# A change to a kernel

A Trainium2 kernel in Tile for eight cores. Each change is traced through the code before it is run; then its result is given, and at the end why.

## The inputs

From the reference program:

~~~python
kernel_name = 'mk_adaln_ffn_d1_seqx_r2_54912a'
_drawn_inputs = setup_float32
def setup_float32(seed: int=0):
    np.random.seed(seed)
    _w = jnp.asarray
    def _rec_inputs():
        import jax
        import jax.numpy as jnp
        _rk = jax.random.key(0)
        x = -7.109e-05 + 0.9999 * jax.random.normal(jax.random.fold_in(_rk, 1), (8, 512, 512), jnp.float32)
        _lenS = 512 - jax.random.randint(jax.random.fold_in(_rk, 7), (8,), 0, max(1, 512 // 4) + 1, jnp.int32)
        _lenS2 = 512 - jax.random.randint(jax.random.fold_in(_rk, 8), (8,), 0, max(1, 512 // 4) + 1, jnp.int32)
        cond_512 = 0.0061147 + 1.02565 * jax.random.normal(jax.random.fold_in(_rk, 11), (8, 256), jnp.float32)
        return (x, cond_512)
    x, cond_512 = _rec_inputs()
    def _L0_cond_setup():
        import jax, jax.numpy as jnp
        import numpy as np
        W_DIM = 256
        CLAMP = 256.0
        key = jax.random.key(0)
        ks = jax.random.split(key, 6)
        B, L, C = (8, 4096, 512)
        return {'x': jax.random.normal(ks[0], (B, L, C), dtype=jnp.float32), 'w': jax.random.normal(ks[1], (B, W_DIM), dtype=jnp.float32), 'weight': jax.random.normal(ks[2], (C, C), dtype=jnp.float32), 'bias': jax.random.normal(ks[3], (C,), dtype=jnp.float32), 'affine_w': jax.random.normal(ks[4], (C, W_DIM), dtype=jnp.float32), 'affine_b': jnp.ones((C,), dtype=jnp.float32)}
    _L0_cond_all = _L0_cond_setup()
    _L0_cond_in = {k: v for k, v in _L0_cond_all.items() if k in ('weight', 'bias', 'affine_w', 'affine_b')}
    del _L0_cond_all
    def _L0_ffn_setup():
        import jax, jax.numpy as jnp
        import numpy as np
        from math import ceil
        CAPACITY_FACTOR = 2.0
        MIN_CAPACITY = 4
        key = jax.random.key(0)
        ks = jax.random.split(key, 4)
        B, S, D, Di, E = (4, 1024, 512, 2048, 8)
        x = jax.random.normal(ks[0], (B, S, D), dtype=jnp.float32)
        Wr = jax.random.normal(ks[1], (D, E), dtype=jnp.float32) * D ** (-0.5)
        W1 = jax.random.normal(ks[2], (E, D, Di), dtype=jnp.float32) * D ** (-0.5)
        b1 = jnp.zeros((E, Di), dtype=jnp.float32)
        W2 = jax.random.normal(ks[3], (E, Di, D), dtype=jnp.float32) * Di ** (-0.5)
        b2 = jnp.zeros((E, D), dtype=jnp.float32)
        return {'x': x, 'Wr': Wr, 'W1': W1, 'b1': b1, 'W2': W2, 'b2': b2}
    _L0_ffn_all = _L0_ffn_setup()
    _L0_ffn_in = {k: v for k, v in _L0_ffn_all.items() if k in ('Wr', 'W1', 'b1', 'W2', 'b2')}
    del _L0_ffn_all
    return {'x': x, 'cond_512': cond_512, 'L0_cond_weight': _L0_cond_in['weight'], 'L0_cond_bias': _L0_cond_in['bias'], 'L0_cond_affine_w': _L0_cond_in['affine_w'], 'L0_cond_affine_b': _L0_cond_in['affine_b'], 'L0_ffn_Wr': _L0_ffn_in['Wr'], 'L0_ffn_W1': _L0_ffn_in['W1'], 'L0_ffn_b1': _L0_ffn_in['b1'], 'L0_ffn_W2': _L0_ffn_in['W2'], 'L0_ffn_b2': _L0_ffn_in['b2']}
def setup_float32(seed=0):
    import zlib
    import numpy as np
    out = dict(_drawn_inputs(seed))
    spreads = {'L0_cond_affine_b': (1.0, 0.2), 'L0_ffn_b1': (0.0, 0.272), 'L0_ffn_b2': (0.0, 0.1)}
    factors = {}
    for name, (base, spread) in spreads.items():
        noise = np.random.default_rng([zlib.crc32(name.encode()), seed]).standard_normal(out[name].shape)
        drawn = base * np.exp(spread * noise) if base else spread * noise
        out[name] = jnp.asarray(drawn.astype(out[name].dtype))
    for name, factor in factors.items():
        out[name] = (out[name] * factor).astype(out[name].dtype)
    return out
def setup_inputs():
    return {k: jnp.asarray(v).astype(jnp.bfloat16) for k, v in setup_float32(0).items()}
~~~

## The kernel

This version passes the check below.

~~~python
import numpy as np
from concourse import mybir
import concourse.bass as bass
from concourse.libnrt import PhysicalAddress, get_dma_mask_from_physical, logical_to_physical_core_id
RG = [list(range(8))]
BF = mybir.dt.bfloat16
F16 = mybir.dt.float16
F32 = mybir.dt.float32
I16 = mybir.dt.int16
U32 = mybir.dt.uint32
ALU = mybir.AluOpType
ACT = mybir.ActivationFunctionType
AX = mybir.AxisListType
AXES = ("core_a", "core_b", "hbm")
PIECES = ((0, 128), (128, 128), (256, 128), (384, 128))
ROUNDS = 5
BITS = 4
def input_shard_spec():
    return {
        "x": (AXES, None, None),
        "cond_512": (AXES, None),
        "L0_ffn_W1": (AXES, None, None),
        "L0_ffn_b1": (AXES, None),
        "L0_ffn_W2": (AXES, None, None),
        "L0_ffn_b2": (AXES, None),
    }
def _pack(cols):
    out, off, o = [], {}, 0
    for n, a in cols.items():
        off[n] = (o, a.shape[1])
        o += a.shape[1]
        out.append(a)
    return np.concatenate(out, 1), off
def _consts():
    p = np.arange(128)
    f = {}
    f["ident"] = np.eye(128)
    f["rk"] = np.stack([(p % 16 + 1) * 2.0 ** (-BITS * (i + 1)) for i in range(ROUNDS)], 1)
    h = {}
    h["tri"] = (p[:, None] < p[None, :]) - 8192.0 * np.eye(128)
    h["ones"] = np.ones((128, 128))
    r = np.zeros((128, 16))
    r[p, p % 16] = 1.0
    h["r16"] = r
    fi = np.arange(32)
    h["row"] = p[:, None] * 4 + (fi % 4)[None, :] + 512 * (fi // 4)[None, :] - 2048
    jc = np.tile(np.repeat(np.arange(8) * 128 - 8192, 32), (128, 1))
    return _pack(f), _pack(h), jc.astype(np.int16)
def rows_to_owners(cc, sems, dense, rcv):
    n = 4 // len(rcv)
    rows = dense[:].rearrange("(s p t) d -> s p t d", s=8, p=128)
    for q, r in enumerate(rcv):
        inc = cc.remote_dma_broadcast_einops(
            r.rearrange("p s t d -> p s (t d)"),
            rows[:, :, q * n : (q + 1) * n, :].rearrange("s p t d -> s p (t d)"),
            remote_sem=sems[q], rearrange="R S p f -> S p R f",
        )
        cc.wait_inc(sems[q], inc, acquire=[r])
def to_rank0(tc, cc, sems, sent, fin, oall, order):
    for arm in tc.SwitchCoreId([mybir.EngineType.Pool]):
        rank = arm.logical % 8
        chip = [logical_to_physical_core_id(arm.logical - rank + r, arm.node_id_4, trn_type="TRN2") for r in range(8)]
        reach = [get_dma_mask_from_physical(src, chip[0]) for src in chip]
        masks = [sum(1 << e for e in [e for e in range(16) if m >> e & 1][:8]) for m in reach]
        pa = PhysicalAddress.from_phys(chip[0])
        if rank == 0:
            for q in order:
                cc.wait_inc(sems[q], sum(bin(m).count("1") for m in masks[1:]), acquire=[oall[q][:, 1:]])
        else:
            for q in order:
                cc.remote_dma(
                    oall[q][:, rank], fin[:, 2 * q : 2 * q + 2, :], remote_sem=sems[q], pid=pa.pnc, routing_id=pa.rid,
                    dma_engine_mask=masks[rank], local_sem=sent,
                )
            cc.wait_inc(
                sent, len(order) * bin(masks[rank]).count("1"),
                acquire_for_writing=[fin[:, 2 * q : 2 * q + 2, :] for q in order],
            )
def kernel(tc, ins, outs):
    nc = tc.nc
    out = outs[0]
    (cf_np, cf_off), (ch_np, ch_off), jc_np = _consts()
    cf_d = nc.inline_tensor(cf_np.astype(np.float32), name="constf")
    ch_d = nc.inline_tensor(ch_np.astype(np.float16), name="consth")
    jc_d = nc.inline_tensor(jc_np, name="constj")
    with (
        tc.sbuf_pool(name="sb", bufs=1) as sb,
        tc.tile_pool(name="dr", bufs=1, space=bass.MemoryType.DRAM) as dr,
    ):
        frctx = tc.tile_pool(name="fr", bufs=1)
        fr = frctx.__enter__()
        psctx = tc.tile_pool(name="ps", bufs=2, space=bass.MemoryType.PSUM)
        ps = psctx.__enter__()
        aff = fr.tile([128, 4, 256], BF, name="aff")
        condb = fr.tile([128, 256], BF, name="condb")
        affb = fr.tile([128, 4], BF, name="affb")
        wn = fr.tile([128, 4, 512], BF, name="wn")
        xn = sb.tile([128, 4, 512], BF, name="xn")
        cb = sb.tile([128, 128], BF, name="cb")
        ch = fr.tile([128, ch_np.shape[1]], F16, name="ch")
        cf = fr.tile([128, cf_np.shape[1]], F32, name="cf")
        jc = fr.tile([128, 256], I16, name="jc")
        bcol = sb.tile([128, 4], BF, name="bcol")
        wr = sb.tile([128, 4, 8], BF, name="wr")
        w1 = sb.tile([128, 4, 2048], BF, name="w1", tag="w1rcv")
        w2 = sb.tile([128, 16, 512], BF, name="w2")
        b1 = sb.tile([128, 16], BF, name="b1")
        b2 = sb.tile([128, 512], BF, name="b2")
        def CB(n):
            return cb[:]
        def CH(n):
            o, w = ch_off[n]
            return ch[:, o : o + w]
        def CF(n):
            o, w = cf_off[n]
            return cf[:, o : o + w]
        w1v = ins["L0_ffn_W1"][0].rearrange("(t p) c -> p t c", p=128)
        with nc.allow_non_contiguous_dma(reason="small column loads"):
            affv = ins["L0_cond_affine_w"].rearrange("(t p) c -> p t c", p=128)
            wnv = ins["L0_cond_weight"].rearrange("(t p) c -> p t c", p=128)
            xnv = ins["x"][0].rearrange("(t p) c -> p t c", p=128)
            nc.sync.dma_start(out=condb[:], in_=ins["cond_512"][0:1, :].to_broadcast([128, 256]))
            for h in range(2):
                nc.sync.dma_start(out=aff[:, 2 * h : 2 * h + 2, :], in_=affv[:, 2 * h : 2 * h + 2, :])
            for h in range(2):
                nc.sync.dma_start(out=wn[:, :, h * 256 : h * 256 + 256], in_=wnv[:, :, h * 256 : h * 256 + 256])
                if h == 0:
                    nc.sync.dma_start(out=affb[:], in_=ins["L0_cond_affine_b"].rearrange("(t p) -> p t", p=128))
            for h in range(2):
                nc.sync.dma_start(out=xn[:, :, h * 256 : h * 256 + 256], in_=xnv[:, :, h * 256 : h * 256 + 256])
            nc.sync.dma_start(out=wr[:], in_=ins["L0_ffn_Wr"].rearrange("(t p) e -> p t e", p=128))
            nc.sync.dma_start(out=bcol[:], in_=ins["L0_cond_bias"].rearrange("(t p) -> p t", p=128))
            nc.sync.dma_start(out=cf[:], in_=cf_d[:])
            nc.sync.dma_start(out=ch[:], in_=ch_d[:])
            nc.sync.dma_start(out=jc[:], in_=jc_d[:])
            nc.sync.dma_start(out=b1[:], in_=ins["L0_ffn_b1"][0].rearrange("(t p) -> p t", p=128))
            nc.sync.dma_start(out=b2[:], in_=ins["L0_ffn_b2"][0:1, :].to_broadcast([128, 512]))
            nc.sync.dma_start(out=w1[:, :, 0:1024], in_=w1v[:, :, 0:1024])
        def warm_pe(n, acc):
            for _ in range(n):
                nc.tensor.matmul(acc[:], CB("ident"), xn[:, 0, :], start=True, stop=True)
        man0 = tc.manual_schedule(
            engines={mybir.EngineType.PE, mybir.EngineType.DVE, mybir.EngineType.Activation}
        )
        man0.__enter__()
        dz = fr.tile([128, 512], BF, name="dz")
        nc.vector.memset(dz[:], 0.0)
        mhalf = fr.tile([128, 4], F32, name="mhalf")
        nc.vector.memset(mhalf[:], -0.5)
        ones = fr.tile([128, 128], F32, name="ones")
        nc.vector.memset(ones[:], 1.0)
        eps = fr.tile([1, 4], F32, name="eps")
        nc.vector.memset(eps[:], 1e-8)
        diag = fr.tile([128, 128], I16, name="diag")
        nc.gpsimd.iota(diag[:], pattern=[[1, 128]], base=0, channel_multiplier=-1)
        nc.vector.tensor_scalar(out=cb[:], in0=diag[:], scalar1=0, scalar2=None, op0=ALU.is_equal)
        warm = fr.tile([128, 1], F32, name="warm")
        nc.scalar.activation(out=warm[:], in_=mhalf[:, 0:1], func=ACT.Exp)
        def spin(n, tag, bufs):
            pz = ps.tile([128, 512], F32, name="pz", tag=tag, bufs=bufs)
            for _ in range(n):
                nc.tensor.matmul(pz[:], dz[:, 0:128], dz[:], start=True, stop=True)
        spin(8, "tp", 2)
        sacc = fr.tile([128, 4], F32, name="sacc")
        jst = fr.tile([128, 4, 256], BF, name="jst")
        for c in range(4):
            nc.vector.scalar_tensor_tensor(
                out=jst[:, c, :], in0=aff[:, c, :], scalar=1.0, in1=condb[:], op0=ALU.mult, op1=ALU.mult,
                accum_out=sacc[:, c : c + 1],
            )
        sty = sb.tile([128, 4], F32, name="sty")
        nc.vector.scalar_tensor_tensor(
            out=sty[:], in0=sacc[:], scalar=1.0 / 16.0, in1=affb[:], op0=ALU.mult, op1=ALU.add
        )
        biasf = sb.tile([128, 4], F32, name="biasf")
        nc.gpsimd.tensor_copy(out=biasf[:], in_=bcol[:])
        b1f = sb.tile([128, 16], F32, name="b1f")
        nc.gpsimd.tensor_copy(out=b1f[:], in_=b1[:])
        nwr = fr.tile([128, 4, 8], BF, name="nwr")
        nc.gpsimd.tensor_scalar(out=nwr[:], in0=wr[:], scalar1=-1.0, scalar2=None, op0=ALU.mult)
        wT = fr.tile([128, 4, 512], BF, name="wT")
        xT = fr.tile([128, 4, 512], BF, name="xT")
        sq = fr.tile([128, 4, 512], F32, name="sq")
        pw_ = [None] * 4
        pss = ps.tile([128, 4], F32, name="pss", tag="sm")
        pl = ps.tile([128, 4, 24], F32, name="pl", tag="sm")
        def w_tr(c):
            pw_[c] = ps.tile([128, 512], BF, name=f"pwt{c}", tag="mm", bufs=4)
            for o in range(4):
                nc.tensor.transpose(pw_[c][:, o * 128 : (o + 1) * 128], wn[:, o, c * 128 : (c + 1) * 128], CB("ident"))
        def w_ev(c):
            nc.vector.tensor_scalar(
                out=wT[:, c, :], in0=pw_[c][:], scalar1=sty[:, c : c + 1], scalar2=None, op0=ALU.mult
            )
        def w_sq(c):
            nc.scalar.activation(out=sq[:, c, :], in_=pw_[c][:], func=ACT.Square, scale=sty[:, c : c + 1])
        def x_tr(c):
            pt = ps.tile([128, 512], BF, name="pt", tag="tp")
            for t in range(4):
                nc.tensor.transpose(pt[:, t * 128 : (t + 1) * 128], xn[:, t, c * 128 : (c + 1) * 128], CB("ident"))
            if c == 0:
                nc.vector.tensor_copy(out=xT[:, c, :], in_=pt[:])
            else:
                nc.scalar.copy(out=xT[:, c, :], in_=pt[:])
        def ss_mm(src, last):
            for o in range(4):
                nc.tensor.matmul(
                    pss[:, o : o + 1], src[:, o * 128 : (o + 1) * 128], ones[:, 0:1], start=False, stop=(last and o == 3)
                )
        py = [None] * 4
        def y_mm(o, cs):
            if py[o] is None:
                py[o] = ps.tile([128, 512], F32, name=f"py{o}", tag="mm", bufs=4)
            for c in cs:
                nc.tensor.matmul(py[o][:], wT[:, c, o * 128 : (o + 1) * 128], xT[:, c, :], start=(c == 0), stop=(c == 3))
        for c in range(4):
            w_tr(c)
            if c == 1:
                nc.tensor.matmul(pss[:], ones[0:1, :], eps[:], start=True, stop=False)
        for c in range(4):
            w_sq(c)
        w_ev(0)
        w_ev(1)
        x_tr(0)
        x_tr(1)
        ss_mm(sq[:, 0, :], False)
        s12 = fr.tile([128, 512], F32, name="s12")
        s123 = fr.tile([128, 512], F32, name="s123")
        nc.vector.tensor_tensor(out=s12[:], in0=sq[:, 1, :], in1=sq[:, 2, :], op=ALU.add)
        nc.vector.tensor_tensor(out=s123[:], in0=s12[:], in1=sq[:, 3, :], op=ALU.add)
        w_ev(2)
        w_ev(3)
        x_tr(2)
        y_mm(0, (0,))
        y_mm(1, (0,))
        x_tr(3)
        ss_mm(s123, True)
        dco = sb.tile([128, 4], F32, name="dco")
        ss = fr.tile([128, 4], F32, name="ss")
        nc.vector.tensor_copy(out=ss[:], in_=pss[:])
        nc.gpsimd.tensor_tensor(out=dco[:], in0=ss[:], in1=mhalf[:], op=ALU.pow)
        for c in (1, 2, 3):
            y_mm(0, (c,))
            y_mm(1, (c,))
        wd = fr.tile([128, 4, 2, 8], BF, name="wd")
        wdf = fr.tile([128, 4, 8], F32, name="wdf")
        dbc = dco[:].unsqueeze(2).to_broadcast([128, 4, 8])
        nc.vector.tensor_tensor(out=wd[:, :, 0], in0=wr[:], in1=dbc, op=ALU.mult)
        nc.vector.tensor_tensor(out=wdf[:], in0=wr[:], in1=dbc, op=ALU.mult)
        nc.vector.tensor_tensor(out=wd[:, :, 1], in0=wdf[:], in1=wd[:, :, 0], op=ALU.subtract)
        zb = fr.tile([128, 4, 512], BF, name="zb")
        yT = fr.tile([128, 4, 512], BF, name="yT")
        exc = fr.tile([128, 3, 512], BF, name="exc")
        def z_ev(o):
            nc.scalar.activation(
                out=zb[:, o, :], in_=py[o][:], func=ACT.Identity, scale=dco[:, o : o + 1], bias=biasf[:, o : o + 1]
            )
        def clip(o):
            nc.vector.tensor_scalar(
                out=yT[:, o, :], in0=zb[:, o, :], scalar1=256.0, scalar2=-256.0, op0=ALU.min, op1=ALU.max
            )
            if o < 3:
                nc.vector.tensor_tensor(out=exc[:, o, :], in0=yT[:, o, :], in1=zb[:, o, :], op=ALU.subtract)
        def pe_mm(src, w, o, last=False):
            for t in range(4):
                nc.tensor.matmul(
                    pl[:, t, 0:8], src[:, o, t * 128 : (t + 1) * 128], w[:, o, :], start=False, stop=(last and t == 3)
                )
        pA = ps.tile([128, 4, 16], F32, name="pA", tag="sm")
        nc.tensor.matmul(
            pl[:].rearrange("p t k -> p (t k)"), dz[:, 0:128], dz[:, 0:96], start=True, stop=False
        )
        for o in range(4):
            nc.tensor.matmul(
                pl[:, :, 0:8], bcol[:, o : o + 1].to_broadcast([128, 128]),
                wr[:, o : o + 1, :].to_broadcast([128, 4, 8]), start=False, stop=False,
            )
        y_mm(2, range(4))
        z_ev(0)
        z_ev(1)
        clip(0)
        for c in range(4):
            for o in range(4):
                nc.tensor.matmul(
                    pA[:, c, :], wn[:, o, c * 128 : (c + 1) * 128], wd[:, o].rearrange("p k e -> p (k e)"),
                    start=(o == 0), stop=(o == 3),
                )
        y_mm(3, range(4))
        af = fr.tile([128, 4, 8], F32, name="af")
        A = fr.tile([128, 4, 3, 8], BF, name="A")
        sbc = sty[:].unsqueeze(2).to_broadcast([128, 4, 8])
        clip(1)
        nc.vector.tensor_tensor(out=A[:, :, 0], in0=pA[:, :, 0:8], in1=sbc, op=ALU.mult)
        nc.vector.tensor_tensor(out=af[:], in0=pA[:, :, 0:8], in1=sbc, op=ALU.mult)
        nc.vector.tensor_tensor(out=A[:, :, 2], in0=pA[:, :, 8:16], in1=sbc, op=ALU.mult)
        nc.vector.tensor_tensor(out=A[:, :, 1], in0=af[:], in1=A[:, :, 0], op=ALU.subtract)
        z_ev(2)
        clip(2)
        z_ev(3)
        pe_mm(exc, wr, 0)
        pe_mm(exc, wr, 1)
        for c in range(4):
            for t in range(4):
                nc.tensor.matmul(
                    pl[:, t, :], xT[:, c, t * 128 : (t + 1) * 128], A[:, c].rearrange("p k e -> p (k e)"),
                    start=False, stop=False,
                )
        pe_mm(exc, wr, 2)
        clip(3)
        pe_mm(zb, nwr, 3)
        pe_mm(yT, wr, 3, last=True)
        lg = fr.tile([128, 4, 8], F32, name="lg")
        mx = fr.tile([128, 4], F32, name="mx")
        ex = fr.tile([128, 4, 8], F32, name="ex")
        sm = fr.tile([128, 4], F32, name="sm_")
        sc = sb.tile([128, 8, 4], F32, name="sc")
        sown = sb.tile([128, 8, 4], F32, name="sown")
        yr = fr.tile([128, 4, 512], BF, name="yr")
        def yr_tr(t):
            pt = ps.tile([128, 512], BF, name="pt", tag="mm", bufs=4)
            for o in range(4):
                nc.tensor.transpose(pt[:, o * 128 : (o + 1) * 128], yT[:, o, t * 128 : (t + 1) * 128], CB("ident"))
            return pt
        nc.vector.tensor_reduce(
            out=lg[:], in_=pl[:].rearrange("p t (k e) -> p t e k", e=8), axis=AX.X, op=ALU.add
        )
        nc.vector.tensor_reduce(out=mx[:], in_=lg[:], axis=AX.X, op=ALU.max)
        nc.vector.tensor_tensor(out=lg[:], in0=lg[:], in1=mx[:].unsqueeze(2).to_broadcast([128, 4, 8]), op=ALU.subtract)
        nc.scalar.activation(out=ex[:], in_=lg[:], func=ACT.Exp)
        nc.vector.tensor_reduce(out=sm[:], in_=ex[:], axis=AX.X, op=ALU.add)
        nc.vector.reciprocal(out=sm[:], in_=sm[:])
        nc.vector.tensor_tensor(
            out=sc[:].rearrange("p e t -> p t e"), in0=ex[:], in1=sm[:].unsqueeze(2).to_broadcast([128, 4, 8]), op=ALU.mult
        )
        nc.scalar.copy(out=yr[:, 0, :], in_=yr_tr(0)[:])
        nc.scalar.copy(out=yr[:, 1, :], in_=yr_tr(1)[:])
        nc.vector.tensor_copy(out=yr[:, 2, :], in_=yr_tr(2)[:])
        nc.vector.tensor_copy(out=yr[:, 3, :], in_=yr_tr(3)[:])
        spin(3, "tp", 2)
        iot = fr.tile([128, 128, 32], I16, name="iot")
        nc.gpsimd.iota(iot[:], pattern=[[1, 128], [0, 32]], base=0, channel_multiplier=0)
        yall = dr.tile([4096, 512], BF, name="yall")
        with tc.collective(replica_groups=RG, shared_outs=[sown[:], yall[:]], sems=2, stream="a") as cc:
            inc = cc.remote_dma_broadcast_einops(
                sown[:], sc[:], remote_sem=cc.sems[0], rearrange="R p S t -> S p R t"
            )
            cc.wait_inc(cc.sems[0], inc, acquire=[sown[:]])
            inc = cc.remote_dma_broadcast_einops(
                yall[:].rearrange("(r p t) d -> r p (t d)", r=8, p=128), yr[:].rearrange("p t d -> p (t d)"),
                remote_sem=cc.sems[1], repeat="R p f -> S R p f",
            )
            cc.wait_inc(cc.sems[1], inc, acquire=[yall[:]])
        stab = dr.tile([4096, 1], F32, name="stab")
        with nc.allow_non_contiguous_dma(reason="four scores at a time"):
            nc.sync.dma_start(out=stab[:].rearrange("(b p t) o -> p b (t o)", b=8, p=128), in_=sown[:])
        nc.sync.dma_start(out=w1[:, :, 1024:2048], in_=w1v[:, :, 1024:2048])
        sv = sown[:].rearrange("p r t -> p (r t)")
        pr = ps.tile([128, 4, 128], F32, name="pr", tag="mm", bufs=4)
        so = sown[:].rearrange("p b t -> p t b")
        for th_ in range(2):
            srp = fr.tile([128, 2, 8, 16], F32, name=f"srp{th_}")
            src = so[:, 2 * th_ : 2 * th_ + 2].unsqueeze(3).to_broadcast([128, 2, 8, 16])
            if th_ == 0:
                nc.vector.tensor_copy(out=srp[:], in_=src)
            else:
                nc.scalar.copy(out=srp[:], in_=src)
            for t in range(2):
                nc.tensor.transpose(pr[:, th_ * 2 + t, :], srp[:, t].rearrange("p g r -> p (g r)"), CF("ident"))
        prf = pr[:].rearrange("p a b -> p (a b)")
        pw = ps.tile([128, 512], F32, name="pw", tag="mm", bufs=4)
        RK = CF("rk")
        th = RK[:, 0:1]
        lo = None
        lork = RK[:, 1:2]
        for i in range(ROUNDS):
            cnt = sb.tile([128, 1], F16, name="cnt", tag="cnt", bufs=2)
            jk = fr.tile([128, 512], BF, name="jk")
            nc.vector.tensor_scalar(
                out=jk[:], in0=prf, scalar1=th, scalar2=0.0, op0=ALU.is_ge, op1=ALU.add, accum_out=cnt[:]
            )
            if i > 0:
                lo2 = sb.tile([128, 1], F32, name=f"lo{i}")
                if lo is None:
                    nc.vector.tensor_scalar(out=lo2[:], in0=n[:], scalar1=step, scalar2=None, op0=ALU.mult)
                else:
                    nc.vector.tensor_scalar(out=lo2[:], in0=n[:], scalar1=step, scalar2=lo, op0=ALU.mult, op1=ALU.add)
                lo = lo2[:]
                lk = sb.tile([128, 1], F32, name=f"lk{i}")
                nxt = RK[:, i + 1 : i + 2] if i < ROUNDS - 1 else 2.0 ** (-BITS * ROUNDS)
                nc.vector.tensor_scalar(out=lk[:], in0=lo, scalar1=nxt, scalar2=None, op0=ALU.add)
                lork = lk[:]
            pc = ps.tile([128, 16], F32, name="pc", tag="sm")
            nc.tensor.matmul(pc[:], cnt[:].to_broadcast([128, 128]), CH("r16"), start=True, stop=True)
            warm_pe(3, pw)
            n = sb.tile([128, 1], F32, name=f"n{i}")
            jn = fr.tile([128, 16], F32, name="jn")
            nc.vector.tensor_scalar(
                out=jn[:], in0=pc[:], scalar1=1023.5, scalar2=0.0, op0=ALU.is_ge, op1=ALU.add, accum_out=n[:]
            )
            step = 2.0 ** (-BITS * (i + 1))
            th2 = sb.tile([128, 1], F32, name=f"th{i}")
            nc.vector.tensor_scalar(out=th2[:], in0=n[:], scalar1=step, scalar2=lork, op0=ALU.mult, op1=ALU.add)
            th = th2[:]
        lo2 = sb.tile([128, 1], F32, name="lo_last")
        nc.vector.tensor_scalar(out=lo2[:], in0=n[:], scalar1=step, scalar2=lo, op0=ALU.mult, op1=ALU.add)
        lo = lo2[:]
        mk = fr.tile([128, 64], F16, name="mk")
        nc.vector.tensor_scalar(out=mk[:, 0:32], in0=sv, scalar1=th, scalar2=None, op0=ALU.is_ge)
        nc.vector.scalar_tensor_tensor(
            out=mk[:, 32:64], in0=sv, scalar=lo, in1=mk[:, 0:32], op0=ALU.is_ge, op1=ALU.subtract
        )
        ptot = ps.tile([128, 64], F32, name="ptot", tag="sm")
        ptri = ps.tile([128, 64], F32, name="ptri", tag="sm")
        nc.tensor.matmul(ptot[:], CH("ones"), mk[:], start=True, stop=True)
        nc.tensor.matmul(ptri[:], CH("tri"), mk[:], start=True, stop=True)
        warm_pe(9, pw)
        scn = fr.tile([128, 65], F32, name="scn")
        nc.vector.memset(scn[:, 0:1], 0.0)
        nc.vector.tensor_tensor_scan(
            out=scn[:, 1:65], data0=ptot[:], data1=mk[:], initial=0.0, op0=ALU.add, op1=ALU.bypass
        )
        pos = fr.tile([128, 64], F32, name="pos")
        nc.vector.tensor_tensor(out=pos[:], in0=ptri[:], in1=scn[:, 0:64], op=ALU.add)
        posi = fr.tile([128, 32], I16, name="posi")
        nc.vector.tensor_tensor(out=posi[:], in0=pos[:, 0:32], in1=pos[:, 32:64], op=ALU.min)
        plo = fr.tile([128, 32], I16, name="plo")
        phi = fr.tile([128, 32], I16, name="phi")
        nc.vector.tensor_scalar(out=plo[:], in0=posi[:], scalar1=127, scalar2=None, op0=ALU.bitwise_and)
        nc.vector.tensor_scalar(out=phi[:], in0=posi[:], scalar1=-128, scalar2=None, op0=ALU.bitwise_and)
        ob = fr.tile([128, 8, 32], F16, name="ob")
        obr = fr.tile([128, 8, 32], F16, name="obr")
        oa = fr.tile([128, 128, 32], F16, name="oa")
        pi = ps.tile([128, 8], F32, name="pi", tag="sm")
        def lo_onehot(f0, f1):
            nc.vector.tensor_tensor(
                out=oa[:, :, f0:f1], in0=iot[:, :, f0:f1],
                in1=plo[:, f0:f1].unsqueeze(1).to_broadcast([128, 128, f1 - f0]), op=ALU.is_equal,
            )
        nc.vector.tensor_tensor(
            out=ob[:], in0=jc[:].rearrange("p (j f) -> p j f", f=32),
            in1=phi[:].unsqueeze(1).to_broadcast([128, 8, 32]), op=ALU.is_equal,
        )
        for f0, f1 in ((0, 12), (12, 22), (22, 28), (28, 32)):
            lo_onehot(f0, f1)
            if f0 == 0:
                nc.vector.tensor_tensor(
                    out=obr[:], in0=ob[:], in1=CH("row").unsqueeze(1).to_broadcast([128, 8, 32]), op=ALU.mult
                )
            for f in range(f0, f1):
                nc.tensor.matmul(pi[:], oa[:, :, f], obr[:, :, f], start=(f == 0), stop=(f == 31))
            if f0 == 0:
                warm_pe(1, pw)
        idx = sb.tile([128, 8], U32, name="idx")
        nc.vector.tensor_scalar(out=idx[:], in0=pi[:], scalar1=2048.0, scalar2=None, op0=ALU.add)
        warm_pe(9, pw)
        man0.__exit__(None, None, None)
        psctx.__exit__(None, None, None)
        frctx.__exit__(None, None, None)
        with (
            tc.tile_pool(name="ps2", bufs=2, space=bass.MemoryType.PSUM, reuse_waits="tile") as ps,
            tc.tile_pool(name="lt", bufs=1, reuse_waits="tile") as lt,
        ):
            man = tc.manual_schedule(
                engines={mybir.EngineType.Pool, mybir.EngineType.PE, mybir.EngineType.DVE}
            )
            man.__enter__()
            ysT = sb.tile([128, 4, 1024], BF, name="ysT")
            hT = lt.tile([128, 16, 1024], BF, name="hT")
            ysels = []
            for j in range(8):
                ysel = sb.tile([128, 512], BF, name=f"ysel{j}")
                ysels.append(ysel)
                nc.gpsimd.indirect_dma_start(
                    out=ysel[:], out_offset=None, in_=yall[:, :],
                    in_offset=bass.IndirectOffsetOnAxis(ap=idx[:, j : j + 1], axis=0),
                )
            G = sb.tile([128, 8], F32, name="G")
            for j in range(8):
                nc.gpsimd.indirect_dma_start(
                    out=G[:, j : j + 1], out_offset=None, in_=stab[:, :],
                    in_offset=bass.IndirectOffsetOnAxis(ap=idx[:, j : j + 1], axis=0),
                )
            def rows_t(j):
                pt = ps.tile([128, 512], BF, name="pt2", tag="tp2")
                for d in range(4):
                    nc.tensor.transpose(
                        pt[:, d * 128 : (d + 1) * 128], ysels[j][:, d * 128 : (d + 1) * 128], CB("ident")
                    )
                nc.vector.tensor_copy(
                    out=ysT[:, :, j * 128 : (j + 1) * 128], in_=pt[:].rearrange("p (d s) -> p d s", d=4)
                )
            def ffn1(s0, sn, m):
                ph = ps.tile([128, 512], F32, name="ph", tag="mm2", bufs=6)
                for d in range(4):
                    nc.tensor.matmul(
                        ph[:, 0:sn], w1[:, d, m * 128 : (m + 1) * 128], ysT[:, d, s0 : s0 + sn],
                        start=(d == 0), stop=(d == 3),
                    )
                nc.scalar.activation(
                    out=hT[:, m, s0 : s0 + sn], in_=ph[:, 0:sn], func=ACT.Gelu, bias=b1f[:, m : m + 1]
                )
            rows_t(0)
            for m in range(16):
                ffn1(0, 128, m)
                if m in (2, 6, 10):
                    rows_t({2: 1, 6: 2, 10: 3}[m])
            for m in range(16):
                ffn1(128, 384, m)
                if m < 4:
                    rows_t(4 + m)
            nc.gpsimd.tensor_copy(out=w2[:, 0, 0:1], in_=ysels[7][:, 0:1])
            nc.sync.dma_start(out=w2[:], in_=ins["L0_ffn_W2"][0].rearrange("(t p) c -> p t c", p=128))
            zero = sb.tile([128, 512], BF, name="zero")
            nc.gpsimd.tensor_copy(out=zero[:, 0:1], in_=ysels[7][:, 0:1])
            nc.gpsimd.memset(zero[:], 0.0)
            dense = [dr.tile([4096, n], BF, name=f"dense{i}") for i, (_, n) in enumerate(PIECES)]
            for i, (_, n) in enumerate(PIECES):
                nc.sync.dma_start(
                    out=dense[i][:].rearrange("(p a b) d -> p a (b d)", p=128, b=512 // n),
                    in_=zero[:].unsqueeze(1).to_broadcast([128, 32 * n // 512, 512]),
                )
            oall = [[lt.tile([128, 8, 2, 256], BF, name=f"oall{h}_{q}") for q in range(2)] for h in range(2)]
            for o in oall[0] + oall[1]:
                nc.gpsimd.memset(o[:], 0.0)
            for m in range(16):
                ffn1(512, 512, m)
            gb2 = lt.tile([128, 8, 512], BF, name="gb2")
            for j in range(8):
                nc.vector.tensor_scalar(out=gb2[:, j, :], in0=b2[:], scalar1=G[:, j : j + 1], scalar2=None, op0=ALU.mult)
            rcv0 = sb.tile([128, 8192], BF, name="rcv0", tag="w1rcv")
            rcv = [
                [rcv0[:, 0:4096].rearrange("p (s t d) -> p s t d", s=8, t=4)],
                [rcv0[:, c : c + 2048].rearrange("p (s t d) -> p s t d", s=8, t=2) for c in (4096, 6144)],
                [lt.tile([128, 8, 4, 128], BF, name="rcv2")],
                [lt.tile([128, 8, 2, 128], BF, name=f"rcv3{q}") for q in range(2)],
            ]
            fin = [lt.tile([128, 4, 256], BF, name=f"fin{h}") for h in range(2)]
            scat = [[] for _ in PIECES]
            def ffn2(i, j):
                c0, n = PIECES[i]
                po = ps.tile([128, 256], F32, name="po", tag="mm2", bufs=6)
                for m in range(16):
                    nc.tensor.matmul(
                        po[:, 0:n], hT[:, m, j * 128 : (j + 1) * 128], w2[:, m, c0 : c0 + n],
                        start=(m == 0), stop=(m == 15),
                    )
                ct = lt.tile([128, n], BF, name="ct", tag="ct", bufs=24)
                nc.vector.scalar_tensor_tensor(
                    out=ct[:], in0=po[:, 0:n], scalar=G[:, j : j + 1], in1=gb2[:, j, c0 : c0 + n],
                    op0=ALU.mult, op1=ALU.add,
                )
                s = nc.gpsimd.indirect_dma_start(
                    out=dense[i][:, :], out_offset=bass.IndirectOffsetOnAxis(ap=idx[:, j : j + 1], axis=0),
                    in_=ct[:], in_offset=None,
                )
                for q in scat[i]:
                    tc.declare_no_dep(s.ins, q.ins, reason="rows of different slots are different rows")
                scat[i].append(s)
            def views(i, q):
                c0, n = PIECES[i]
                nt = 4 // len(rcv[i])
                ts = slice(q * nt, (q + 1) * nt)
                return rcv[i][q][:], xn[:, ts, c0 : c0 + n], fin[c0 // 256][:, ts, c0 % 256 : c0 % 256 + n], [nt, n]
            def keep(i, q, src):
                c0, n = PIECES[i]
                nc.vector.tensor_copy(out=oall[c0 // 256][q][:, 0, :, c0 % 256 : c0 % 256 + n], in_=src)
            def sum_pe(i, q):
                r, x, f, (nt, n) = views(i, q)
                pf = ps.tile([128, 512], F32, name="pf", tag="mm2", bufs=6)
                pv = pf[:, 0 : nt * n].rearrange("p (t d) -> p t d", t=nt)
                nc.tensor.matmul(pv, CB("ident"), x, start=True, stop=False)
                mms = []
                for k in range(8):
                    mms.append(nc.tensor.matmul(pv, CB("ident"), r[:, k], start=False, stop=(k == 7)))
                nc.scalar.copy(out=f, in_=pv)
            summed = {}
            def sum_dve(i, q):
                r, x, f, (nt, n) = views(i, q)
                acc = lt.tile([128, 4, nt, n], BF, name="acc", tag="acc", bufs=2)
                for k in range(2):
                    nc.vector.tensor_tensor(
                        out=acc[:, 2 * k : 2 * k + 2], in0=r[:, 4 * k : 4 * k + 2], in1=r[:, 4 * k + 2 : 4 * k + 4], op=ALU.add
                    )
                    yield
                nc.vector.tensor_tensor(out=acc[:, 0:2], in0=acc[:, 0:2], in1=acc[:, 2:4], op=ALU.add)
                yield
                nc.vector.tensor_tensor(out=acc[:, 0], in0=acc[:, 0], in1=acc[:, 1], op=ALU.add)
                summed[i] = nc.vector.tensor_tensor(out=f, in0=acc[:, 0], in1=x, op=ALU.add)
                if nt == 2:
                    keep(i, q, f)
                else:
                    keep(i, 0, f[:, 0:2])
                    keep(i, 1, f[:, 2:4])
                yield
            def store(queue, h, t, after):
                st = queue.dma_start(
                    out=out[:, t * 128 : (t + 1) * 128, h * 256 : (h + 1) * 256].rearrange("r p d -> p r d"),
                    in_=oall[h][t // 2][:, :, t % 2, :],
                )
                if after is not None:
                    tc.add_manual_dep(
                        st.ins, after.ins.name,
                        mybir.DependencyInfo(mybir.DependencyClass.Sync, mybir.DependencyReason.DATA),
                        reason="the last exchange goes first on the DMA engines",
                    )
            def stores(jobs):
                engines = {q.engine: None for q, *_ in jobs}
                for arm in tc.SwitchCoreId(list(engines)):
                    if arm.logical % 8 == 0:
                        for job in jobs:
                            store(*job)
            with (
                tc.collective(
                    replica_groups=RG, sems=14, stream="c",
                    shared_outs=[r[:] for rs in rcv for r in rs] + [o[:] for o in oall[0] + oall[1]],
                ) as cc,
            ):
                def exchange(i, sems):
                    rows_to_owners(cc, sems, dense[i], [r[:] for r in rcv[i]])
                for j in range(8):
                    ffn2(0, j)
                ffn2(1, 0)
                ffn2(1, 1)
                ffn2(1, 2)
                exchange(0, cc.sems[0:1])
                s0, s1, s2, s3 = sum_dve(0, 0), sum_dve(1, 0), sum_dve(1, 1), sum_dve(2, 0)
                for j in range(3, 8):
                    ffn2(1, j)
                ffn2(2, 0)
                next(s0)
                ffn2(2, 1)
                next(s0)
                exchange(1, cc.sems[1:3])
                ffn2(2, 2)
                next(s0)
                ffn2(2, 3)
                next(s0)
                ffn2(2, 4)
                next(s1)
                next(s1)
                ffn2(2, 5)
                next(s1)
                next(s1)
                to_rank0(tc, cc, cc.sems[6:8], cc.sems[10], fin[0], oall[0], (0,))
                ffn2(2, 6)
                next(s2)
                next(s2)
                ffn2(2, 7)
                next(s2)
                next(s2)
                ffn2(3, 0)
                to_rank0(tc, cc, cc.sems[6:8], cc.sems[11], fin[0], oall[0], (1,))
                ffn2(3, 1)
                ffn2(3, 2)
                exchange(2, cc.sems[3:4])
                stores([(nc.sync, 0, t, None) for t in range(2)])
                for j in range(3, 8):
                    ffn2(3, j)
                exchange(3, cc.sems[4:6])
                for _ in s3:
                    pass
                pw = ps.tile([128, 512], F32, name="pw", tag="mm2", bufs=6)
                for k in range(21):
                    nc.tensor.matmul(pw[:], CB("ident"), w2[:, k % 16, :], start=True, stop=True)
                for q in range(2):
                    sum_pe(3, q)
                    keep(3, q, views(3, q)[2])
                    to_rank0(tc, cc, cc.sems[8:10], cc.sems[12 + q], fin[1], oall[1], (q,))
                stores([(nc.sync, 0, 2, summed[2]), (nc.scalar, 0, 3, summed[2])] + [((nc.sync, nc.scalar)[t % 2], 1, t, None) for t in range(4)])
            man.__exit__(None, None, None)
~~~

## The check

Each version is built for the chip and then run in the instruction-level simulator with its race detector on. The run must end, and the outputs must be finite and agree with the reference within bounds. A version can fail by a data race, a semaphore race, a deadlock, NaN or inf, wrong values, a read of memory that it has not written, or a refusal by the build. The simulator fills memory that was never written with NaN and refuses most reads of bytes that still belong to an earlier tile. Tile gives a tile its slot at its first write; tiles of one tag take their slots in the order in which the code first writes them, while other ready work may be reordered; a deadlock over slots is found when the kernel is built.

## Change 1, to the kernel above

~~~diff
--- before.py
+++ after.py
@@ -56,7 +56,7 @@
             remote_sem=sems[q], rearrange="R S p f -> S p R f",
         )
         cc.wait_inc(sems[q], inc, acquire=[r])
-def to_rank0(tc, cc, sems, sent, fin, oall, order):
+def to_rank0(tc, cc, sent, jobs):
     for arm in tc.SwitchCoreId([mybir.EngineType.Pool]):
         rank = arm.logical % 8
         chip = [logical_to_physical_core_id(arm.logical - rank + r, arm.node_id_4, trn_type="TRN2") for r in range(8)]
@@ -64,17 +64,17 @@
         masks = [sum(1 << e for e in [e for e in range(16) if m >> e & 1][:8]) for m in reach]
         pa = PhysicalAddress.from_phys(chip[0])
         if rank == 0:
-            for q in order:
-                cc.wait_inc(sems[q], sum(bin(m).count("1") for m in masks[1:]), acquire=[oall[q][:, 1:]])
+            for sem, _, oall, q, c in jobs:
+                cc.wait_inc(sem, sum(bin(m).count("1") for m in masks[1:]), acquire=[oall[q][:, 1:, :, c]])
         else:
-            for q in order:
+            for sem, fin, oall, q, c in jobs:
                 cc.remote_dma(
-                    oall[q][:, rank], fin[:, 2 * q : 2 * q + 2, :], remote_sem=sems[q], pid=pa.pnc, routing_id=pa.rid,
+                    oall[q][:, rank, :, c], fin[:, 2 * q : 2 * q + 2, c], remote_sem=sem, pid=pa.pnc, routing_id=pa.rid,
                     dma_engine_mask=masks[rank], local_sem=sent,
                 )
             cc.wait_inc(
-                sent, len(order) * bin(masks[rank]).count("1"),
-                acquire_for_writing=[fin[:, 2 * q : 2 * q + 2, :] for q in order],
+                sent, len(jobs) * bin(masks[rank]).count("1"),
+                acquire_for_writing=[fin[:, 2 * q : 2 * q + 2, c] for _, fin, _, q, c in jobs],
             )
 def kernel(tc, ins, outs):
     nc = tc.nc
@@ -611,7 +611,7 @@
                             store(*job)
             with (
                 tc.collective(
-                    replica_groups=RG, sems=14, stream="c",
+                    replica_groups=RG, sems=17, stream="c",
                     shared_outs=[r[:] for rs in rcv for r in rs] + [o[:] for o in oall[0] + oall[1]],
                 ) as cc,
             ):
@@ -641,7 +641,7 @@
                 ffn2(2, 5)
                 next(s1)
                 next(s1)
-                to_rank0(tc, cc, cc.sems[6:8], cc.sems[10], fin[0], oall[0], (0,))
+                to_rank0(tc, cc, cc.sems[10], [(cc.sems[6], fin[0], oall[0], 0, slice(0, 256))])
                 ffn2(2, 6)
                 next(s2)
                 next(s2)
@@ -649,7 +649,7 @@
                 next(s2)
                 next(s2)
                 ffn2(3, 0)
-                to_rank0(tc, cc, cc.sems[6:8], cc.sems[11], fin[0], oall[0], (1,))
+                to_rank0(tc, cc, cc.sems[11], [(cc.sems[7], fin[0], oall[0], 1, slice(0, 256))])
                 ffn2(3, 1)
                 ffn2(3, 2)
                 exchange(2, cc.sems[3:4])
@@ -659,12 +659,13 @@
                 exchange(3, cc.sems[4:6])
                 for _ in s3:
                     pass
+                to_rank0(tc, cc, cc.sems[16], [(cc.sems[14 + q], fin[1], oall[1], q, slice(0, 128)) for q in range(2)])
                 pw = ps.tile([128, 512], F32, name="pw", tag="mm2", bufs=6)
                 for k in range(21):
                     nc.tensor.matmul(pw[:], CB("ident"), w2[:, k % 16, :], start=True, stop=True)
                 for q in range(2):
                     sum_pe(3, q)
                     keep(3, q, views(3, q)[2])
-                    to_rank0(tc, cc, cc.sems[8:10], cc.sems[12 + q], fin[1], oall[1], (q,))
+                    to_rank0(tc, cc, cc.sems[12 + q], [(cc.sems[8 + q], fin[1], oall[1], q, slice(128, 256))])
                 stores([(nc.sync, 0, 2, summed[2]), (nc.scalar, 0, 3, summed[2])] + [((nc.sync, nc.scalar)[t % 2], 1, t, None) for t in range(4)])
             man.__exit__(None, None, None)
~~~

### Trace

1. Hunks, in order.
 - `to_rank0` signature: `(tc, cc, sent, jobs)`, each job `(sem, fin, oall, q, c)`.
 - Rank 0 arm: one wait per job, acquiring `oall[q][:, 1:, :, c]`.
 - Sender arm: `remote_dma` from `fin[:, 2*q:2*q+2, c]` to `oall[q][:, rank, :, c]`, then a wait on `sent` for `len(jobs)` times the mask count.
 - `sems=14` becomes `sems=17`.
 - Two calls for half 0 are rewritten with `sems[6]`/`sems[10]` and `sems[7]`/`sems[11]`, `c = slice(0, 256)`.
 - A new call after `for _ in s3`: `sems[14]`, `sems[15]`, local `sems[16]`, half 1, columns 0:128.
 - The calls in the last loop send only columns 128:256 with `sems[8+q]`, `sems[12+q]`.

2. Rewritten half-0 calls. Before, `order=(0,)` with `sems[6:8]` used `sems[0]` of the slice, which is index 6; `order=(1,)` used index 7. The new tuples name 6 and 7 directly. `slice(0, 256)` covers the whole last dim of `fin0` and `oall0_q`, so the bytes are the same. The wait was `len(order)` = 1 times the mask count; `len(jobs)` = 1 gives the same. Nothing changes for half 0.

3. Unpacking. The rank 0 loop is `for sem, _, oall, q, c in jobs`; the sender loop is `for sem, fin, oall, q, c in jobs`; the comprehension `for _, fin, _, q, c in jobs` has five names, and `_` repeated is legal. Jobs are built as lists, so each arm of `SwitchCoreId` can iterate them again and `len(jobs)` works. The five fields match at every call. `sems` and `order` from the old signature do not survive in the body.

4. Semaphore indices. Exchanges use 0, 1..2, 3, 4..5. Half 0 uses 6, 7 remote and 10, 11 local. The last loop uses 8, 9 remote and 12, 13 local. The new call uses 14, 15 remote and 16 local. The highest is 16, and `sems=17` gives 0..16. Does any index serve two waits? Each remote index appears in one call with one q, each local index in one call. None is shared. Three more against the 256 hardware semaphores on the core, of which some are reserved, is small growth.

5. Counts. Rank 0 waits on `sems[14]` for the sum of `masks[1:]` bits; with 8 engines per mask that is 56, coming from seven senders of one DMA each. The same holds on `sems[15]` for q=1. A sender with mask count 8 waits for 2*8 = 16 on `sems[16]`, fed by its two DMAs. Two DMAs in flight share one semaphore: can the wait pass early? The Trainium skill's DMA page warns that a partial threshold can be met by increments of a later DMA. Here the threshold is the sum of every increment that will ever come, so no mixture meets it before both finish. The single wait after both closes it.

6. Does the data in columns 0:128 of `fin[1]` exist before the new send? Piece 2 is `(256, 128)`, so `views(2, 0)` gives `fin[1][:, 0:4, 0:128]`, nt = 4. `s3 = sum_dve(2, 0)` has not been advanced before; `for _ in s3: pass` runs all of it: two adds, a fold, the final add with `out=f`, then `keep(2, 0, f[:, 0:2])` and `keep(2, 1, f[:, 2:4])`. The new call comes after that loop in code, so the recorded read of `fin[1][:, 0:2, 0:128]` and `[:, 2:4, 0:128]` depends on the DVE write and gets its semaphore wait from Tile. Both q halves are covered: rows t 0..1 and 2..3.

7. Columns 128:256. Piece 3 is `(384, 128)`, so `views(3, q)` gives `fin[1][:, 2q:2q+2, 128:256]`, written by `nc.scalar.copy(out=f, in_=pv)` in `sum_pe(3, q)`. The send with `slice(128, 256)` follows in the same trip. For q=0 rows 0..1, for q=1 rows 2..3. The two sends per q add up to the 256 columns of the old one; no column is missing or sent twice.

8. Does the ScalarE write of columns 128:256 race with the outbound read of 0:128? The bytes are disjoint within each row: 256 bytes each of a 512-byte row. Even if dependencies were tracked more coarsely, the sender's `wait_inc` with `acquire_for_writing` stands earlier on Pool and needs nothing from that copy, so a wait for it would end.

9. Landing side. Rank r writes `oall[1][q][:, r, :, 0:128]` on rank 0, and later `[:, r, :, 128:256]`. Rank 0 itself writes slot 0 through `keep`, slots 1..7 being remote. The zero memsets of `oall` are issued before the collective is entered, and `oall` is in `shared_outs` in full; the earlier sends of half 0 rest on the same entry. What signals readiness inside the collective is not printed. The early send is still later in each Pool stream than four exchanges, whose waits need data from every rank, rank 0 included, and rank 0's memsets precede its own sends on Pool.

10. Final reads. `store(..., 1, t, ...)` reads `oall[1][t // 2][:, :, t % 2, :]`, all 8 slots and 256 columns. Writers: `keep(2, ·)` for slot 0 columns 0:128, `keep(3, q)` for slot 0 columns 128:256, acquire on `sems[14+q]` for slots 1..7 columns 0:128, acquire on `sems[8+q]` for the rest. All four stand before `stores` in code and all are recorded accesses on the tile. A dropped acquire would leave half the columns of slots 1..7 unordered; the acquire `oall[q][:, 1:, :, c]` with both slices covers those slots.

11. Deadlock. Pool is manually scheduled. Its tail is now: scatters of piece 3, exchange(3) wait, new sends or waits, final sends or waits. Rank 0 blocks at `sems[14]` until each other rank finishes `s3`. `s3` on DVE needs `rcv2`, acquired in exchange(2), earlier on Pool, and the DVE work of `ffn2(3, ·)` before it. Those need PE, ScalarE-free steps and G, none of which waits for a later Pool instruction. The `ct` pool has 24 buffers for 32 tiles, whose reuse waits are on scatters already issued before exchange(3). A sender's wait on `sems[16]` needs only its own DMAs. `sum_pe(3, q)` needs `rcv3`, acquired before the new call. No cycle appears between ranks: every rank other than 0 waits only for its own sends.

12. Shapes. Source `fin[:, 2q:2q+2, 0:128]` is [128, 2, 128], destination `oall[q][:, rank, :, 0:128]` is [128, 2, 128], both BF, with 256-byte runs. Partition is dim 0 and later dims step within the row: 256 elements in `fin` (row 1024) and 256 in `oall` (row 4096). Runs under 512 B are slower per the DMA specification, and the neighbouring half is sent by the same core only after the wait on `sems[16]`. The SBUF footprint is unchanged.

13. Weighing. The riskiest new access is the early read of `fin[1]` columns 0:128 with its landing in `oall[1]`; `for _ in s3: pass` directly before it and the acquire per job close it. The remaining uncertainty is in unprinted builder rules for partial slices of a shared output and for 17 semaphores. The forecast is that the version passes.

Verdict before the run: it passes the check (chance of passing: 88 in 100).

### Result

The version was refused by the build.

~~~text
AssertionError: expected contiguous dims after the partition dim: ap=[[1024, 128], [256, 2], [1, 128]]
~~~

## Trying a fix

The message says that an access pattern is not contiguous behind its partition dim. Its row of 1024 elements is that of `fin[h]`, [128, 4, 256]; `[256, 2], [1, 128]` is `fin[:, 2 * q : 2 * q + 2, c]` with a 128-column `c`. Two runs of 128 elements start 256 apart, so they do not join. At full width, 256 columns make the two rows one run of 512. The narrow `c` in the new half-1 calls set the fault off, and the last loop's `slice(128, 256)` repeats it. The destination `oall[q][:, rank, :, c]` has the same gap. Each `remote_dma` needs one run per partition on both sides. Sending one row at a time supplies that without changing the layouts that `views`, `keep` and `store` use; both counts must then double.

~~~diff
--- before.py
+++ after.py
@@ -66,13 +66,14 @@
         if rank == 0:
             for sem, _, oall, q, c in jobs:
-                cc.wait_inc(sem, sum(bin(m).count("1") for m in masks[1:]), acquire=[oall[q][:, 1:, :, c]])
+                cc.wait_inc(sem, 2 * sum(bin(m).count("1") for m in masks[1:]), acquire=[oall[q][:, 1:, :, c]])
         else:
             for sem, fin, oall, q, c in jobs:
-                cc.remote_dma(
-                    oall[q][:, rank, :, c], fin[:, 2 * q : 2 * q + 2, c], remote_sem=sem, pid=pa.pnc, routing_id=pa.rid,
-                    dma_engine_mask=masks[rank], local_sem=sent,
-                )
+                for t in range(2):
+                    cc.remote_dma(
+                        oall[q][:, rank, t, c], fin[:, 2 * q + t, c], remote_sem=sem, pid=pa.pnc, routing_id=pa.rid,
+                        dma_engine_mask=masks[rank], local_sem=sent,
+                    )
             cc.wait_inc(
-                sent, len(jobs) * bin(masks[rank]).count("1"),
+                sent, 2 * len(jobs) * bin(masks[rank]).count("1"),
                 acquire_for_writing=[fin[:, 2 * q : 2 * q + 2, c] for _, fin, _, q, c in jobs],
             )
~~~

Each transfer now has one run per partition at both ends: 128 elements for half 1, 256 for half 0. Two transfers per job double each sender's contribution, and the remote and local totals double with them, so each wait still covers every increment on its semaphore. The byte coverage is unchanged. The remaining risk is that the build or the detector objects to the strided slices still declared in `acquire=` and `acquire_for_writing=`, or to two sends on one semaphore. A pass is likely. Chance of passing: 82 in 100.

The patched version passed the check.

The build now accepts the patched version and the check passes; it was not run on a chip. The patch cures the fault for the check: each source is one run, and bytes and order stay. "On both sides" is likely at most: the message shows the source alone, and no run paired a gapped destination with a contiguous source. The row split also reaches half 0, whose whole-row sends built before, so one-transfer jobs are given up there too.

## Why change 1 failed

In the source of a `remote_dma`, the dims after the partition dim must merge into one contiguous run. The rule comes from the build's message. The passing kernel was protected because it always sent whole rows of `fin`, where the step from row to row equals the number of columns sent.

On a chip. The build refuses this version, so no program exists and nothing reaches a chip.

The trace in hindsight. Step 12 went wrong. It wrote "256 elements in `fin` (row 1024)" and "256-byte runs", then judged only partition legality and DMA speed. It assumed that a remote DMA takes a gapped operand. A merge test was available: 256 ≠ 128 for the new slices, against 256 = 256 for half 0. The printed hint is that every earlier remote operand collapses to one run per partition and slot; `rows_to_owners` even regroups with `p s t d -> p s (t d)`. Step 7 checked only that the write precedes the send and that the two slices cover the columns. Step 13 did name unprinted builder rules for partial slices, but of the shared output, while the refused slice is the source.

Steps 8, 9, 11 and 12 also treat `cc.wait_inc` as a blocking Pool instruction. By default it executes nothing; this core's later accesses to the acquired buffers wait, and for `acquire_for_writing` its later writes. So "Rank 0 blocks at `sems[14]`" is false, and the second half's send is not held by `sems[16]`. Step 11's "every rank other than 0 waits only for its own sends" is false too: the exchanges make each rank's sums wait for data from all eight ranks. Step 6 lists one fold, but `sum_dve` has two before the final add. With two transfers per job in the patched version, step 5's 56 and 16 for masks of 8 engines become 112 and 32.

To carry over. To carry over: when a `remote_dma` is narrowed to a column slice of a tile with several rows per partition, check that in the source, and likely in the destination too, each step after the partition dim equals the product of the inner counts; otherwise send row by row and multiply the remote and local totals by the number of transfers, or give each such slice its own tile. The message shows the rule for the source alone; the repair makes the destination contiguous as well.
